# A change to a kernel

A Trainium2 kernel in Tile for eight cores. Each change is traced through the code before it is run; then its result is given, and at the end why.

## The inputs

From the reference program:

~~~python
kernel_name = 'mk_seq_preln_d1_jaxref_r4_629980'
~~~

The reference program's inputs, by name, type and shape, before any split over the cores:

~~~text
L0_attn_hidden_states: bfloat16 [4, 1024, 512]
L0_attn_q_w: bfloat16 [512, 512]
L0_attn_q_b: bfloat16 [512]
L0_attn_k_w: bfloat16 [512, 512]
L0_attn_k_b: bfloat16 [512]
L0_attn_v_w: bfloat16 [512, 512]
L0_attn_v_b: bfloat16 [512]
L0_attn_o_w: bfloat16 [512, 512]
L0_attn_o_b: bfloat16 [512]
L0_ffn_gating_w: bfloat16 [512, 8]
L0_ffn_w1: bfloat16 [8, 512, 2048]
L0_ffn_b1: bfloat16 [8, 2048]
L0_ffn_w2: bfloat16 [8, 2048, 512]
L0_ffn_b2: bfloat16 [8, 512]
~~~

## The kernel

This version passes the check below. Parts that the changes do not touch are left out, as marked.

~~~python
import concourse.bass as bass
import concourse.tile as tile
from concourse import mybir
from concourse.libnrt import PhysicalAddress
from concourse.masks import make_identity
from concourse.replica_groups import logical_to_physical_core_id
BF = mybir.dt.bfloat16
F32 = mybir.dt.float32
I32 = mybir.dt.int32
U32 = mybir.dt.uint32
ALU = mybir.AluOpType
ACT = mybir.ActivationFunctionType
AX = mybir.AxisListType
P = 128
NC = 8
ALL = [list(range(8))]
CAP = 1280
NT = CAP // P
ROUNDS = [(0, 512), (512, 896), (896, 1152), (1152, 1280)]
LAST = ROUNDS[3][0]
ENG = mybir.EngineType
def input_shard_spec():
    core = ("core_a", "core_b", "hbm")
    return {
        "L0_attn_hidden_states": (("core_a", "core_b"), "hbm", None),
        "L0_ffn_w1": (core, None, None),
        "L0_ffn_b1": (core, None),
        "L0_ffn_w2": (core, None, None),
        "L0_ffn_b2": (core, None),
    }
def _peer(arm, r):
    return logical_to_physical_core_id(arm.logical - arm.logical % NC + r, arm.node_id_4)
def kernel(tc, ins, outs):
# ... lines 34 to 37 left out
    with ExitStack() as ctx:
        sb = ctx.enter_context(tc.sbuf_pool(name="sb", bufs=1))
# ... lines 40 to 42 left out
        at = at_cm.__enter__()
        ps = ctx.enter_context(tc.psum_pool(name="ps", bufs=6))
        ps2 = ctx.enter_context(tc.psum_pool(name="ps2", bufs=2))
        pid_v = nc.vector.partition_id()
        ctx.enter_context(tc.manual_schedule(engines={ENG.PE, ENG.DVE, ENG.Activation}))
        fin_all = sb.tile([P, 4, 8, 512], BF, name="fin_all")
        x_sb = at.tile([P, 4, 512], BF, name="x_sb")
        nc.sync.dma_start(out=x_sb[:], in_=x_in[0].rearrange("(i p) d -> p i d", p=P))
        kb1 = at.tile([2, 512], BF, name="kb1")
        nc.vector.memset(kb1[:], 1.0)
        wnat = {}
        wn_all = at.tile([P, 4, 4, 512], BF, name="wn_all")
        def load_w(n):
            wnat[n] = wn_all[:, len(wnat)]
            nc.sync.dma_start(
                out=wnat[n], in_=ins[f"L0_attn_{n}_w"][:, :].rearrange("(o p) d -> p o d", p=P))
# ... lines 59 to 61 left out
        vb = at.tile([P, 512], BF, name="vb")
        nc.sync.dma_start(out=vb[:], in_=ins["L0_attn_v_b"][:].unsqueeze(0).broadcast_to([P, 512]))
        load_w("q")
        qb_bf = sb.tile([P, 4], BF, name="qb_bf")
        nc.sync.dma_start(out=qb_bf[:], in_=ins["L0_attn_q_b"][:].rearrange("(m p) -> p m", p=P))
        gw = sb.tile([P, 4, 8], BF, name="gw")
        nc.sync.dma_start(out=gw[:], in_=ins["L0_ffn_gating_w"][:, :].rearrange("(c p) e -> p c e", p=P))
        ob_bf = sb.tile([P, 4], BF, name="ob_bf")
        nc.sync.dma_start(out=ob_bf[:], in_=ins["L0_attn_o_b"][:].rearrange("(m p) -> p m", p=P))
        load_w("o")
        obrow = at.tile([1, 512], BF, name="obrow")
        nc.sync.dma_start(out=obrow[:], in_=ins["L0_attn_o_b"][:].unsqueeze(0))
        b1_bf = sb.tile([P, 16], BF, name="b1_bf")
        nc.sync.dma_start(out=b1_bf[:], in_=ins["L0_ffn_b1"][0].rearrange("(m p) -> p m", p=P))
        b2_bf = sb.tile([P, 512], BF, name="b2_bf")
        nc.sync.dma_start(out=b2_bf[:], in_=ins["L0_ffn_b2"][:, :].broadcast_to([P, 512]))
        w1 = sb.tile([P, 4, 2048], BF, name="w1")
        nc.sync.dma_start(out=w1[:], in_=ins["L0_ffn_w1"][0].rearrange("(c p) h -> p c h", p=P))
        w2 = sb.tile([P, 16, 512], BF, name="w2")
        ones = sb.tile([P, P], BF, name="ones")
        nc.vector.memset(ones[:], 1.0)
        neghalf = sb.tile([P, 4], F32, name="neghalf")
        nc.vector.memset(neghalf[:], -0.5)
        ident = sb.tile([P, P], BF, name="ident")
        make_identity(nc, ident[:])
        eps6 = sb.tile([P, 1], F32, name="eps6")
        nc.vector.memset(eps6[:], 1e-6)
        neg1 = sb.tile([P, 1], F32, name="neg1")
        nc.vector.memset(neg1[:], -1.0)
        warm = ps2.tile([P, P], F32, name="warm", tag="s")
        for _ in range(28):
            nc.tensor.matmul(warm[:], lhsT=ones[:], rhs=ones[:], start=True, stop=True)
        warm_a = wk.tile([P, 4], F32, name="warm_a")
        nc.scalar.activation(out=warm_a[:], in_=neghalf[:], func=ACT.Exp)
        vaug = at.tile([P, 4, 16, 33], BF, name="vaug")
        nc.vector.memset(vaug[:, :, :, 32:33], 1.0)
        bd = at.tile([P, 4, P], BF, name="bd")
        nc.vector.memset(bd[:], 0.0)
        bdz = at.tile([P, 4, P], BF, name="bdz")
        nc.vector.memset(bdz[:], 0.0)
        ecnt = [0]
        def evac(out_ap, in_ap):
            ecnt[0] += 1
            if ecnt[0] % 2:
                nc.scalar.copy(out=out_ap, in_=in_ap)
            else:
                nc.vector.tensor_copy(out=out_ap, in_=in_ap)
        wT = {}
        def w_transpose(n, engines):
            wT[n] = at.tile([P, 4, 512], BF, name="wT_" + n)
            for c in range(4):
                pt = ps.tile([P, 4, P], BF, name="pt", tag="mm")
                for o in range(4):
                    nc.tensor.transpose(pt[:, o, :], wnat[n][:, o, c * P:(c + 1) * P], ident[:])
                if engines[c] == "a":
                    nc.scalar.copy(out=wT[n][:, c, :], in_=pt[:].rearrange("p a b -> p (a b)"))
                else:
                    nc.vector.tensor_copy(out=wT[n][:, c, :], in_=pt[:].rearrange("p a b -> p (a b)"))
        xrT = at.tile([P, 4, 512], BF, name="xrT")
        xnT = at.tile([P, 4, 512], BF, name="xnT")
        xns = [at.tile([P, 512], BF, name=f"xn{i}") for i in range(4)]
        mv1 = sb.tile([P, 4, 2], F32, name="mv1")
        ve1 = sb.tile([P, 4], F32, name="ve1")
        rs1 = sb.tile([P, 4], F32, name="rs1")
        def st1(i):
            st = wk.tile([P, 6], F32, name="ln_st")
            nc.vector.bn_stats(out=st[:], in_=x_sb[:, i, :])
            nc.vector.bn_aggr(out=mv1[:, i, :], in_=st[:])
        def rstd(rs, ve, mv, i, n):
            nc.vector.tensor_scalar(out=ve[:, i:i + n], in0=mv[:, i:i + n, 1], scalar1=1e-5, scalar2=None, op0=ALU.add)
            nc.gpsimd.tensor_tensor(out=rs[:, i:i + n], in0=ve[:, i:i + n], in1=neghalf[:, 0:n], op=ALU.pow)
        def xn1(i):
            nc.vector.tensor_scalar(out=xns[i][:], in0=x_sb[:, i, :], scalar1=mv1[:, i, 0:1], scalar2=rs1[:, i:i + 1],
                                    op0=ALU.subtract, op1=ALU.mult)
        def xt(i, src, dst, e):
            pt = ps.tile([P, 4, P], BF, name="pt", tag="mm")
            for c in range(4):
                nc.tensor.transpose(pt[:, c, :], src[:, c * P:(c + 1) * P], ident[:])
            if e == "a":
                nc.scalar.copy(out=dst[:, :, i * P:(i + 1) * P], in_=pt[:])
            else:
                nc.vector.tensor_copy(out=dst[:, :, i * P:(i + 1) * P], in_=pt[:])
        for i in range(4):
            xt(i, x_sb[:, i, :], xrT, "a")
        st1(0); rstd(rs1, ve1, mv1, 0, 1); st1(1); rstd(rs1, ve1, mv1, 1, 1)
        xn1(0)
        w_transpose("k", "adad")
        xn1(1); st1(2); rstd(rs1, ve1, mv1, 2, 1); xt(0, xns[0], xnT, "a"); st1(3); rstd(rs1, ve1, mv1, 3, 1)
        xt(1, xns[1], xnT, "a"); xn1(2); xn1(3)
        upper = sb.tile([P, P], BF, name="upper")
        nc.gpsimd.affine_select(out=upper[:], in_=ones[:], pattern=[[1, P]], compare_op=ALU.is_gt,
                                fill=0.0, base=0, channel_multiplier=-1)
        iota_i = sb.tile([P, P], I32, name="iota_i")
        nc.gpsimd.iota(iota_i[:], pattern=[[1, P]], base=0, channel_multiplier=0)
        iota8 = sb.tile([P, 4, 8], F32, name="iota8")
        nc.gpsimd.tensor_copy(out=iota8[:], in_=iota_i[:, 0:8].unsqueeze(1).broadcast_to([P, 4, 8]))
        notfirst = sb.tile([P, 8, 32], F32, name="notfirst")
        nc.gpsimd.memset(notfirst[:], 1.0)
        nc.gpsimd.memset(notfirst[:, :, 0:1], 0.0)
        iota_s = sb.tile([32, CAP], F32, name="iota_s")
        sval = sb.tile([P, NT], F32, name="sval")
        kw = dict(allow_small_or_imprecise_dtypes=True)
        for n0, n1 in ROUNDS[:3]:
            nt = (n1 - n0) // P
            nc.gpsimd.iota(iota_s[:, n0:n1], pattern=[[1, nt], [nt, P]], base=n0, channel_multiplier=0, **kw)
            nc.gpsimd.iota(sval[:, n0 // P:n1 // P], pattern=[[1, nt]], base=n0, channel_multiplier=nt, **kw)
        nc.gpsimd.iota(iota_s[:, LAST:], pattern=[[1, 2], [2, 64]], base=LAST, channel_multiplier=0, **kw)
        for h in range(2):
            nc.gpsimd.iota(sval[64 * h:64 * h + 64, NT - 1:], pattern=[[0, 1]], base=LAST + h, channel_multiplier=2, **kw)
        smax = sb.tile([P, 8], F32, name="smax")
        for g in range(4):
            nc.gpsimd.memset(smax[:, 2 * g:2 * g + 2], float(ROUNDS[g][1] - 1))
        tab = sb.tile([32, 132], BF, name="tab")
        ti = sb.tile([32, 2], I32, name="ti")
        nc.gpsimd.iota(ti[:, 0:1], pattern=[[0, 1]], base=0, channel_multiplier=1)
        qb = sb.tile([P, 4], F32, name="qb")
        nc.gpsimd.tensor_copy(out=qb[:], in_=qb_bf[:])
        qb1 = sb.tile([P, 4], F32, name="qb1")
        nc.gpsimd.tensor_scalar(out=qb1[:], in0=qb[:], scalar1=1.0, scalar2=None, op0=ALU.add)
        b1 = sb.tile([P, 16], F32, name="b1")
        nc.gpsimd.tensor_copy(out=b1[:], in_=b1_bf[:])
        W1s = sb.tile([32, 8, 32], BF, name="W1s")
        own_e = sb.tile([32, 4], BF, name="own_e")
        def consts():
            nc.vector.tensor_scalar(out=ti[:, 1:2], in0=ti[:, 0:1], scalar1=3, scalar2=None, op0=ALU.bitwise_and)
            nc.gpsimd.tensor_copy(out=tab[:, 129:130], in_=ti[:, 1:2])
            nc.vector.tensor_tensor(out=ti[:, 0:1], in0=ti[:, 0:1], in1=ti[:, 1:2], op=ALU.subtract)
            nc.gpsimd.tensor_scalar(out=tab[:, 128:129], in0=ti[:, 0:1], scalar1=128.0, scalar2=None, op0=ALU.mult)
            nc.gpsimd.memset(W1s[:], 0.0)
            nc.vector.tensor_copy(out=own_e[:].unsqueeze(2),
                                  in_=ident[0:32, 0:32].rearrange("k (i e) -> k i e", e=8)[:, :, bass.ds(pid_v, 1)])
            for c in range(8):
                nc.gpsimd.tensor_copy(out=W1s[:, c, 4 * c:4 * c + 4], in_=own_e[:])
        kp = at.tile([P, 4, 512], BF, name="kp", tag="kp")
        obb = at.tile([P, 4, P], BF, name="obb")
        nc.gpsimd.tensor_copy(out=obb[:], in_=ob_bf[:].unsqueeze(2).broadcast_to([P, 4, P]))
        for i in range(4):
            pk = ps.tile([P, 512], F32, name="pk", tag="mm")
            for c in range(4):
                nc.tensor.matmul(pk[:], lhsT=xnT[:, c, i * P:(i + 1) * P], rhs=wT["k"][:, c, :],
                                 start=(c == 0), stop=False)
            nc.tensor.matmul(pk[:], lhsT=ones[0:2, :], rhs=kb1[:], start=False, stop=True)
            e = wk.tile([P, 512], BF, name="elu_e")
            nc.scalar.activation(out=e[:], in_=pk[:], func=ACT.Exp, bias=neg1[:])
            nc.vector.scalar_tensor_tensor(out=kp[:, i, :], in0=e[:], scalar=1.0, in1=pk[:], op0=ALU.min, op1=ALU.max)
            if i == 0:
                w_transpose("v", "aada")
                xt(2, xns[2], xnT, "a"); xt(3, xns[3], xnT, "d")
            if i == 1:
                consts()
            pv = ps.tile([P, 512], F32, name="pv", tag="mm")
            for c in range(4):
                nc.tensor.matmul(pv[:], lhsT=xnT[:, c, i * P:(i + 1) * P], rhs=wT["v"][:, c, :],
                                 start=(c == 0), stop=(c == 3))
            nc.vector.tensor_tensor(out=vaug[:, i, :, 0:32], in0=pv[:].rearrange("p (h e) -> p h e", h=16),
                                    in1=vb[:].rearrange("p (h e) -> p h e", h=16), op=ALU.add)
        w_transpose("q", "adad")
        kv = at.tile([32, 16 * 33], BF, name="kv")
        for g in range(2):
            pkv = ps2.tile([32, 8, 33], F32, name="pkv", tag="s")
            for h in range(8):
                hh = g * 8 + h
                for i in range(4):
                    nc.tensor.matmul(pkv[:, h, :], lhsT=kp[:, i, hh * 32:(hh + 1) * 32], rhs=vaug[:, i, hh, :],
                                     start=(i == 0), stop=(i == 3))
            nc.vector.tensor_copy(out=kv[:, g * 264:(g + 1) * 264], in_=pkv[:].rearrange("p a b -> p (a b)"))
        kv_all = at.tile([32, 8, 16 * 33], BF, name="kv_all")
        with tc.collective(replica_groups=ALL, shared_outs=[kv_all[:]], sems=1) as cc:
            inc = cc.remote_dma_broadcast_einops(kv_all[:], kv[:], remote_sem=cc.sems[0], repeat="R p f -> S p R f")
            cc.wait_inc(cc.sems[0], inc, acquire=[kv_all[:]])
        pgs = ps2.tile([P, 8], F32, name="pgs", tag="s")
        for c in range(4):
            nc.tensor.matmul(pgs[:], lhsT=ones[:], rhs=gw[:, c, :], start=(c == 0), stop=(c == 3))
        gmean = at.tile([P, 8], F32, name="gmean")
        nc.vector.tensor_scalar(out=gmean[:], in0=pgs[:], scalar1=1.0 / 512, scalar2=None, op0=ALU.mult)
        gwf = at.tile([P, 4, 8], F32, name="gwf")
        nc.vector.tensor_tensor(out=gwf[:], in0=gw[:], in1=gmean[:].unsqueeze(1).broadcast_to([P, 4, 8]), op=ALU.subtract)
        gwc = [at.tile([P, 4, 8], BF, name=f"gwc{j}") for j in range(2)]
        nc.vector.tensor_copy(out=gwc[0][:], in_=gwf[:])
        nc.vector.tensor_tensor(out=gwc[1][:], in0=gwf[:], in1=gwc[0][:], op=ALU.subtract)
        qpT = at.tile([P, 4, 512], BF, name="qpT")
        for m in range(4):
            pq = ps.tile([P, 512], F32, name="pq", tag="mm")
            for c in range(4):
                nc.tensor.matmul(pq[:], lhsT=wT["q"][:, c, m * P:(m + 1) * P], rhs=xnT[:, c, :],
                                 start=(c == 0), stop=(c == 3))
            e = wk.tile([P, 512], BF, name="elu_e")
            nc.scalar.activation(out=e[:], in_=pq[:], func=ACT.Exp, bias=qb[:, m:m + 1])
            e1 = wk.tile([P, 512], BF, name="elu_r")
            nc.vector.tensor_scalar(out=e1[:], in0=e[:], scalar1=1.0, scalar2=None, op0=ALU.min)
            nc.vector.scalar_tensor_tensor(out=qpT[:, m, :], in0=pq[:], scalar=qb1[:, m:m + 1], in1=e1[:],
                                           op0=ALU.add, op1=ALU.max)
        nc.scalar.dma_start(out=w2[:], in_=ins["L0_ffn_w2"][0].rearrange("(c p) d -> p c d", p=P))
        w_transpose("o", "adad")
        pwg = ps2.tile([P, 4, 8], F32, name="pwg", tag="s")
        for c in range(4):
            for j in range(2):
                for o in range(4):
                    nc.tensor.matmul(pwg[:, c, :], lhsT=wnat["o"][:, o, c * P:(c + 1) * P], rhs=gwc[j][:, o, :],
                                     start=(j == 0 and o == 0), stop=(j == 1 and o == 3))
        wgs = [at.tile([P, 4, 8], BF, name=f"wg{j}") for j in range(2)]
        nc.vector.tensor_copy(out=wgs[0][:], in_=pwg[:])
        nc.vector.tensor_tensor(out=wgs[1][:], in0=pwg[:], in1=wgs[0][:], op=ALU.subtract)
        plx = ps2.tile([P, 5, 8], F32, name="plx", tag="s")
        for i in range(5):
            for j in range(2):
                for c in range(4):
                    nc.tensor.matmul(plx[:, i, :], lhsT=obb[:, c, :] if i == 4 else xrT[:, c, i * P:(i + 1) * P],
                                     rhs=gwc[j][:, c, :], start=(j == 0 and c == 0), stop=(j == 1 and c == 3))
        lgx = at.tile([P, 5, 8], F32, name="lgx")
        nc.vector.tensor_copy(out=lgx[:], in_=plx[:])
        nc.vector.tensor_tensor(out=lgx[:, 0:4], in0=lgx[:, 0:4], in1=lgx[:, 4:5].broadcast_to([P, 4, 8]), op=ALU.add)
        kvs = at.tile([32, 4, 4, 33], F32, name="kvs")
        pair = pid_v // 2
        kv_pair = kv_all[:].rearrange("p (a b) f -> p a b f", b=2)
        nc.vector.tensor_tensor(out=kvs[:].rearrange("p a b c -> p (a b c)").unsqueeze(1),
                                in0=kv_pair[:, bass.ds(pair, 1), 0, :],
                                in1=kv_pair[:, bass.ds(pair, 1), 1, :], op=ALU.add)
        for r in range(4):
            nc.vector.tensor_copy(out=bd[32 * r:32 * r + 32, :, 32 * r:32 * r + 32], in_=kvs[:, :, r, 0:32])
            nc.scalar.copy(out=bdz[32 * r:32 * r + 32, :, 32 * r:32 * r + 32],
                           in_=kvs[:, :, r, 32:33].broadcast_to([32, 4, 32]))
        aT = at.tile([P, 4, 512], BF, name="aT", tag="kp")
        xnb = at.tile([P, 4, 512], BF, name="xnb")
        pk = sb.tile([P, 4, 262], I32, name="pk")
        mv2 = sb.tile([P, 4, 2], F32, name="mv2")
        rs2 = sb.tile([P, 4], F32, name="rs2")
        ve2 = sb.tile([P, 4], F32, name="ve2")
        zs = at.tile([P, 2, 512], F32, name="zs", tag="wT_k")
        mx = sb.tile([P, 4, 8], F32, name="mx")
        mi = sb.tile([P, 4, 8], U32, name="mi")
        nm = sb.tile([P, 4], F32, name="nm")
        nmr = sb.tile([P, 4], F32, name="nmr")
        Xall = nc.dram_tensor("Xall", [8, P, 4, 512], BF)
        nz = [ps.tile([P, 512], F32, name=f"nz{j}", tag="mm") for j in range(2)]
        nz += [ps2.tile([P, 512], F32, name=f"nz{j}", tag="s") for j in (2, 3)]
        def heads(m):
            pn, pz = nz[2 * (m % 2)], nz[2 * (m % 2) + 1]
            nc.tensor.matmul(pz[:], lhsT=bdz[:, m, :], rhs=qpT[:, m, :], start=True, stop=True)
            nc.tensor.matmul(pn[:], lhsT=bd[:, m, :], rhs=qpT[:, m, :], start=True, stop=True)
            zz = zs[:, m % 2, :]
            nc.scalar.activation(out=zz, in_=pz[:], func=ACT.Identity, bias=eps6[:])
            nc.vector.reciprocal(out=zz, in_=zz)
            nc.vector.tensor_tensor(out=aT[:, m, :], in0=pn[:], in1=zz, op=ALU.mult)
        heads(0); heads(1)
        po_t = [ps.tile([P, 512], F32, name="po", tag="mm") for i in range(4)]
        for i in range(4):
            nc.tensor.matmul(po_t[i][:], lhsT=ones[0:1, :], rhs=obrow[:], start=True, stop=False)
            nc.tensor.matmul(po_t[i][:], lhsT=ident[:], rhs=x_sb[:, i, :], start=False, stop=False)
        def oproj(m):
            for i in range(4):
                nc.tensor.matmul(po_t[i][:], lhsT=aT[:, m, i * P:(i + 1) * P], rhs=wT["o"][:, m, :],
                                 start=False, stop=(m == 3))
        def stat2(i):
            st = wk.tile([P, 6], F32, name="ln_st")
            nc.vector.bn_stats(out=st[:], in_=po_t[i][:])
            nc.vector.bn_aggr(out=mv2[:, i, :], in_=st[:])
        def rs_2(i):
            nc.vector.tensor_scalar(out=nm[:, i:i + 2], in0=mv2[:, i:i + 2, 0], scalar1=-1.0, scalar2=None, op0=ALU.mult)
            rstd(rs2, ve2, mv2, i, 2)
            nc.gpsimd.tensor_tensor(out=nmr[:, i:i + 2], in0=nm[:, i:i + 2], in1=rs2[:, i:i + 2], op=ALU.mult)
        def xn2(i):
            nc.scalar.activation(out=xnb[:, i, :], in_=po_t[i][:], func=ACT.Identity, scale=rs2[:, i:i + 1],
                                 bias=nmr[:, i:i + 1])
        def s6(i):
            nc.scalar.copy(out=pk[:].bitcast(BF)[:, i, 0:512], in_=po_t[i][:])
        oproj(0); heads(2); oproj(1); heads(3); oproj(2); oproj(3)
        plg = ps2.tile([P, 4, 8], F32, name="plg", tag="s")
        for i in range(4):
            for j in range(2):
                for c in range(4):
                    nc.tensor.matmul(plg[:, i, :], lhsT=aT[:, c, i * P:(i + 1) * P], rhs=wgs[j][:, c, :],
                                     start=(j == 0 and c == 0), stop=(j == 1 and c == 3))
        stat2(0); stat2(1); rs_2(0); xn2(0); xn2(1)
        lg = sb.tile([P, 4, 8], F32, name="lg")
        nc.vector.tensor_tensor(out=lg[:], in0=plg[:], in1=lgx[:, 0:4], op=ALU.add)
        for i in range(4):
            nc.vector.max(out=mx[:, i, :], in_=lg[:, i, :])
        for i in range(4):
            nc.vector.max_index(out=mi[:, i, :], in_max=mx[:, i, :], in_values=lg[:, i, :])
        mif = sb.tile([P, 4, 2], F32, name="mif")
        nc.vector.tensor_copy(out=mif[:], in_=mi[:, :, 0:2])
        ohb = sb.tile([P, 2, 4, 8], F32, name="ohb")
        nc.vector.tensor_tensor(out=ohb[:], in0=iota8[:].unsqueeze(1).broadcast_to([P, 2, 4, 8]),
                                in1=mif[:].rearrange("p i k -> p k i").unsqueeze(3).broadcast_to([P, 2, 4, 8]), op=ALU.is_equal)
        oh = [ohb[:, 0], ohb[:, 1]]
        sel = sb.tile([P, 32], BF, name="sel")
        nc.vector.tensor_tensor(out=sel[:].rearrange("p (i e) -> p i e", i=4), in0=oh[0], in1=oh[1], op=ALU.add)
        pst = ps2.tile([32, P], BF, name="pst", tag="s")
        nc.tensor.transpose(pst[:], sel[:], ident[:])
        cumT = sb.tile([32, P], BF, name="cumT")
        nc.vector.tensor_tensor_scan(out=cumT[:], data0=ones[0:32, :], data1=pst[:], initial=0.0, op0=ALU.mult, op1=ALU.add)
        cum_all = sb.tile([32, 8, P], BF, name="cum_all")
        stat2(2); stat2(3); rs_2(2); xn2(2); xn2(3)
        md = sb.tile([P, 4, 8], F32, name="md")
        nc.vector.tensor_tensor(out=md[:], in0=mx[:], in1=mx[:, :, 0:1].broadcast_to([P, 4, 8]), op=ALU.subtract)
        nc.vector.tensor_tensor(out=md[:], in0=md[:], in1=rs2[:].unsqueeze(2).broadcast_to([P, 4, 8]), op=ALU.mult)
        W2s = sb.tile([32, 8, 32], BF, name="W2s")
        nc.vector.tensor_tensor_scan(out=W2s[:].rearrange("p a b -> p (a b)"),
                                     data0=notfirst[0:32].rearrange("p a b -> p (a b)"),
                                     data1=W1s[:].rearrange("p a b -> p (a b)"), initial=0.0, op0=ALU.mult, op1=ALU.add)
        nc.vector.tensor_tensor(out=W2s[:], in0=W2s[:], in1=W1s[:], op=ALU.subtract)
        for i in range(4):
            s6(i)
        ex = sb.tile([P, 4, 8], F32, name="ex")
        nc.scalar.activation(out=ex[:], in_=md[:], func=ACT.Exp)
        ssum = sb.tile([P, 4], F32, name="ssum")
        nc.vector.tensor_reduce(out=ssum[:], in_=ex[:], axis=AX.X, op=ALU.add)
        rsum = sb.tile([P, 4], F32, name="rsum")
        nc.vector.reciprocal(out=rsum[:], in_=ssum[:])
        g = sb.tile([P, 4, 2], F32, name="g")
        nc.vector.tensor_tensor(out=g[:], in0=ex[:, :, 0:2], in1=rsum[:].unsqueeze(2).broadcast_to([P, 4, 2]), op=ALU.mult)
        gs = sb.tile([P, 4], F32, name="gs")
        nc.vector.tensor_reduce(out=gs[:], in_=g[:], axis=AX.X, op=ALU.add)
        nc.vector.tensor_scalar(out=gs[:], in0=gs[:], scalar1=1e-8, scalar2=None, op0=ALU.add)
        gr = sb.tile([P, 4], F32, name="gr")
        nc.vector.reciprocal(out=gr[:], in_=gs[:])
        wgt = sb.tile([P, 4, 2], F32, name="wgt")
# ... lines 380 to 391 left out
        pbase = ps2.tile([32, 1], F32, name="pbase", tag="s")
        for c in range(8):
            nc.tensor.matmul(pbase[:], lhsT=W2s[:, c, :], rhs=cum_all[:, c, 127:128], start=(c == 0), stop=(c == 7))
        ptab = ps2.tile([32, 128], F32, name="ptab", tag="s")
        for c in range(8):
            nc.tensor.matmul(ptab[:], lhsT=W1s[:, c, :], rhs=cum_all[:, c, :], start=(c == 0), stop=(c == 7))
        bT = sb.tile([32, 1], F32, name="bT")
        nc.vector.tensor_copy(out=bT[:], in_=pbase[:])
        bTi = sb.tile([32, 2], I32, name="bTi")
        nc.vector.tensor_copy(out=bTi[:, 0:1], in_=pbase[:])
        nc.scalar.copy(out=tab[:, 0:128], in_=ptab[:])
        eT = sb.tile([32, 1], F32, name="eT")
# ... lines 404 to 407 left out
        ohT = sb.tile([32, CAP], BF, name="ohT")
        geT = sb.tile([32, CAP], BF, name="geT")
        grow = sb.tile([P, NT], I32, name="grow")
        IG = ((0, 1), (1, 4), (4, 7), (7, 10))
        pxs = {}
        def idx1(q):
            t0, t1 = IG[q]
            cs = slice(t0 * P, t1 * P)
            nc.vector.tensor_scalar(out=geT[:, cs], in0=iota_s[:, cs], scalar1=bT[:], scalar2=None, op0=ALU.is_ge)
            nc.vector.scalar_tensor_tensor(out=ohT[:, cs], in0=iota_s[:, cs], scalar=eT[:], in1=geT[:, cs],
                                           op0=ALU.is_lt, op1=ALU.mult)
            px = ps.tile([P, 3, 132], F32, name="px", tag="mm")
            for t in range(t0, t1):
                nc.tensor.matmul(px[:, t - t0, :], lhsT=ohT[:, t * P:(t + 1) * P], rhs=tab[:], start=True, stop=True)
            pxs[q] = px
        def idx2(q):
# ... lines 424 to 426 left out
            rr = wk.tile([P, 3], F32, name="rr")
            nc.vector.tensor_reduce(out=rr[:, 0:n], in_=px[:, 0:n, 130:132], axis=AX.X, op=ALU.add)
            f = wk.tile([P, 3], F32, name="fr")
            nc.vector.tensor_reduce(out=f[:, 0:n], in_=px[:, 0:n, 128:130], axis=AX.X, op=ALU.add)
            nc.vector.tensor_tensor(out=rr[:, 0:n], in0=sval[:, t0:t1], in1=rr[:, 0:n], op=ALU.subtract)
            cn = wk.tile([P, 3], F32, name="cn")
            for j in range(n):
                junk = wk.tile([P, P], BF, name="junk")
# ... lines 435 to 438 left out
        def keep_warm(n):
            pw = ps.tile([P, 512], F32, name="pw", tag="mm")
            for _ in range(n):
                nc.tensor.matmul(pw[:, 0:P], lhsT=ones[:], rhs=ones[:], start=True, stop=True)
# ... lines 443 to 448 left out
        for T in range(NT):
            xg = ff.tile([P, 512], BF, name=f"xg{T}")
# ... lines 451 to 453 left out
        xT = ff.tile([P, 4, CAP], BF, name="xT")
        hT = ff.tile([P, 16, CAP], BF, name="hT")
        y = ff.tile([P, NT, 512], BF, name="y")
        X1all = nc.dram_tensor("X1all", [8, P, 4, 262], I32)
        Y = nc.dram_tensor("Yall", [8, CAP, 512], BF)
        Yr = Y[:, :, :].rearrange("r s d -> (r s) d")
        YA = [Y[:, n0:n1, :].rearrange("r (p t) d -> r p (t d)", p=P) for n0, n1 in ROUNDS[:3]]
        YB = Y[:, LAST:CAP, :].rearrange("r (q h) d -> r q (h d)", h=2)
        of = out[:, :, :].rearrange("b s d -> (b s) d").rearrange("(g j p) d -> p g j d", p=P, j=8)
        pc = ff.tile([P, 4, 2, 260], I32, name="pc")
        rowc = sb.tile([P, 4, 2, 2], I32, name="rowc")
        wc = sb.tile([P, 4, 2, 2], F32, name="wc")
        ylast = ff.tile([64, 2, 512], BF, name="ylast")
        pid_s = nc.sync.partition_id()
        def tr(T):
            pt = ps.tile([P, 4, P], BF, name="pt", tag="mm")
            for d in range(4):
                nc.tensor.transpose(pt[:, d, :], xgs[T][:, d * P:(d + 1) * P], ident[:])
            evac(xT[:, :, T * P:(T + 1) * P], pt[:])
        def ffn1(n0, n1, only=""):
            n = n1 - n0
            for hc in range(16):
                ph = ps.tile([P, 512], F32, name="ph", tag="mm")
                for d in range(4):
                    nc.tensor.matmul(ph[:, 0:n], lhsT=w1[:, d, hc * P:(hc + 1) * P], rhs=xT[:, d, n0:n1],
                                     start=(d == 0), stop=(d == 3))
                if hc % 2 or only == "a":
                    nc.scalar.activation(out=hT[:, hc, n0:n1], in_=ph[:, 0:n], func=ACT.Relu, bias=b1[:, hc:hc + 1])
                else:
                    nc.vector.tensor_scalar(out=hT[:, hc, n0:n1], in0=ph[:, 0:n], scalar1=b1[:, hc:hc + 1], scalar2=0.0,
                                            op0=ALU.add, op1=ALU.max)
        def ffn2(t):
            py = ps.tile([P, 512], F32, name="py", tag="mm")
            if t == NT - 1:
                nc.tensor.matmul(py[:], lhsT=ones[0:1, :], rhs=b2_bf[0:1, :], start=True, stop=False)
            for hc in range(16):
                nc.tensor.matmul(py[:], lhsT=hT[:, hc, t * P:(t + 1) * P], rhs=w2[:, hc, :],
                                 start=(hc == 0 and t < NT - 1), stop=(hc == 15))
            if t < NT - 1:
                nc.vector.tensor_tensor(out=y[:, t, :], in0=py[:], in1=b2_bf[:], op=ALU.add)
            else:
                nc.vector.tensor_copy(out=ylast[:, 0, :], in_=py[0:64, :])
                nc.scalar.copy(out=ylast[:, 1, :], in_=py[64:128, :])
        for g in range(4):
            for j in range(0, 8, 2):
                nc.gpsimd.memset(fin_all[:, g, j:j + 2], 0.0)
        dmask = sb.tile([32, 8, 8, 4], BF, name="dmask")
        nc.vector.tensor_tensor(
            out=dmask[:],
            in0=ident[0:32, 0:32].rearrange("k (i e) -> k e i", e=8).unsqueeze(2).broadcast_to([32, 8, 8, 4]),
            in1=cum_all[:, :, 127:128].rearrange("k c o -> k o c").unsqueeze(3).broadcast_to([32, 8, 8, 4]), op=ALU.mult)
        tr(0); ffn1(0, P, "a")
        ptot = ps2.tile([P, 256], F32, name="ptot", tag="s")
        nc.tensor.matmul(ptot[:], lhsT=ones[0:32, :], rhs=dmask[:].rearrange("k e c i -> k (e c i)"), start=True, stop=True)
        cum = sb.tile([P, 8, 32], F32, name="cum")
        nc.vector.tensor_tensor_scan(out=cum[:].rearrange("p a b -> p (a b)"), data0=notfirst[:].rearrange("p a b -> p (a b)"),
                                     data1=ptot[:], initial=0.0, op0=ALU.mult, op1=ALU.add)
        base = sb.tile([P, 8, 32], F32, name="base")
        nc.vector.tensor_tensor(out=base[:].rearrange("p a b -> p (a b)"), in0=cum[:].rearrange("p a b -> p (a b)"),
                                in1=ptot[:], op=ALU.subtract)
        ppos = ps2.tile([P, 32], F32, name="ppos", tag="s")
        nc.tensor.matmul(ppos[:], lhsT=upper[:], rhs=sel[:], start=True, stop=True)
        slo = sb.tile([P, 4, 8], F32, name="slo")
        nc.vector.tensor_copy(out=slo[:], in_=base[:, :, bass.ds(pid_v * 4, 4)].rearrange("p e i -> p i e"))
        nc.vector.tensor_tensor(out=slo[:], in0=slo[:], in1=ppos[:].rearrange("p (i e) -> p i e", e=8), op=ALU.add)
        slot = sb.tile([P, 4, 2], F32, name="slot")
        for k in range(2):
            tmp = sb.tile([P, 4, 8], F32, name=f"sltmp{k}")
            nc.vector.tensor_tensor(out=tmp[:], in0=slo[:], in1=oh[k], op=ALU.mult)
            nc.vector.tensor_reduce(out=slot[:, :, k], in_=tmp[:], axis=AX.X, op=ALU.add)
        valid = sb.tile([P, 4, 2], F32, name="valid")
        nc.vector.tensor_scalar(out=valid[:], in0=slot[:], scalar1=float(CAP), scalar2=None, op0=ALU.is_lt)
        nc.vector.tensor_tensor(out=wgt[:], in0=wgt[:], in1=valid[:], op=ALU.mult)
        scap = sb.tile([P, 1], F32, name="scap")
        nc.vector.tensor_copy(out=scap[:], in_=smax[:, bass.ds(pid_v, 1)])
        for cap, c0 in ((scap[:], 256), (float(CAP - 1), 260)):
            sm = sb.tile([P, 4, 2], F32, name=f"sm{c0}")
# ... lines 531 to 533 left out
        late = sb.tile([P, 3, 8], F32, name="late")
# ... lines 535 to 537 left out
        flag = sb.tile([P, 1], F32, name="flag")
        nc.vector.tensor_reduce(out=flag[:], in_=late[:].rearrange("p g e -> p (g e)"), axis=AX.X, op=ALU.add)
        flag_i = sb.tile([P, 1], I32, name="flag_i")
        nc.vector.tensor_copy(out=flag_i[:], in_=flag[:])
        nc.vector.tensor_copy(out=pk[:].bitcast(F32)[:, :, 258:260], in_=wgt[:])
        with tc.collective(replica_groups=ALL, shared_outs=[X1all[:, :, :, :], Y[:, :, :], fin_all[:]], sems=10) as cc:
            def send_y(g):
                t0, t1 = ROUNDS[g][0] // P, ROUNDS[g][1] // P
                if g < 3:
                    cc.remote_dma_broadcast_einops(YA[g],
                                                   y[:, t0:t1, :].rearrange("p t d -> p (t d)"),
                                                   remote_sem=cc.sems[1 + g], repeat="R p f -> S R p f",
                                                   local_sem=cc.sems[9])
                else:
                    cc.remote_dma_broadcast_einops(YB, ylast[:].rearrange("p t d -> p (t d)"),
                                                   remote_sem=cc.sems[1 + g], repeat="R p f -> S R p f",
                                                   local_sem=cc.sems[9])
            def wait_y(g):
                t0, t1 = ROUNDS[g][0] // P, ROUNDS[g][1] // P
                cc.wait_inc(cc.sems[1 + g], 16, acquire=[YA[g] if g < 3 else YB])
            gts, fins = {}, {}
            def unpack():
                nc.gpsimd.tensor_copy(out=rowc[:], in_=pc[:, :, :, 256:258])
                nc.gpsimd.tensor_copy(out=wc[:], in_=pc[:].bitcast(F32)[:, :, :, 258:260])
            def gather(g, which=((0, 0), (0, 1), (1, 0), (1, 1))):
                for i, k in which:
                    gk = gp.tile([P, 512], BF, name=f"gk{i}{k}", bufs=1)
                    nc.gpsimd.indirect_dma_start(out=gk[:], out_offset=None, in_=Yr,
                                                 in_offset=bass.IndirectOffsetOnAxis(ap=rowc[:, g, i, k:k + 1], axis=0))
                    gts[g, i, k] = gk
            def combine(g, rows=(0, 1)):
                if 0 in rows:
                    fins[g] = gp.tile([P, 2, 512], BF, name="fin", bufs=2)
                fin = fins[g]
                for i in rows:
                    acc = gp.tile([P, 512], F32, name="acc", bufs=2)
                    nc.vector.scalar_tensor_tensor(out=acc[:], in0=gts[g, i, 0][:], scalar=wc[:, g, i, 0:1],
                                                   in1=pc[:].bitcast(BF)[:, g, i, 0:512], op0=ALU.mult, op1=ALU.add)
                    nc.vector.scalar_tensor_tensor(out=fin[:, i, :], in0=gts[g, i, 1][:], scalar=wc[:, g, i, 1:2], in1=acc[:],
                                                   op0=ALU.mult, op1=ALU.add)
            def send_fin(g):
                fin = fins[g]
                for arm in tc.SwitchCoreId([ENG.Pool], n=128):
                    me = arm.logical % NC
                    if me < 4:
                        pa = PhysicalAddress.from_phys(_peer(arm, 0), node_id=arm.node_id_4)
                        cc.remote_dma(fin_all[:, g, 2 * me:2 * me + 2, :], fin[:], remote_sem=cc.sems[5 + g],
                                      pid=pa.pnc, routing_id=pa.rid, dma_engine_mask=0xFFFF)
                    if me == 0:
                        cc.wait_inc(cc.sems[5 + g], 64, acquire=[fin_all[:, g]])
            def store(g):
                for j in range(8):
                    nc.sync.dma_start(out=of[:, g, j, :], in_=fin_all[:, g, j])
# ... lines 591 to 626 left out
            store(2); store(3)
            cc.wait_inc(cc.sems[9], 4 * nc.gpsimd.remote_dma_broadcast_local_sem_inc,
                        acquire_for_writing=[y[:], ylast[:]], block_collective=True)
        with tc.If(nc.values_load(flag_i[0:1, 0:1], engines=[ENG.Pool, ENG.DVE, ENG.SP], min_val=0, max_val=24) != 0):
            for t in range(32):
                pf = gp.tile([P, 262], I32, name="pf", bufs=1)
                nc.sync.dma_start(out=pf[:], in_=X1all[t // 4, :, t % 4, :])
                rf = gp.tile([P, 2], I32, name="rf", bufs=2)
                nc.gpsimd.tensor_copy(out=rf[:], in_=pf[:, 260:262])
                gt = []
                for k in range(2):
                    gk = gp.tile([P, 512], BF, name=f"gk{t % 2}{k}", bufs=1)
# ... lines 639 to 641 left out
                acc = gp.tile([P, 512], F32, name="acc", bufs=2)
                nc.vector.scalar_tensor_tensor(out=acc[:], in0=gt[0][:], scalar=pf[:].bitcast(F32)[:, 258:259],
                                               in1=pf[:].bitcast(BF)[:, 0:512], op0=ALU.mult, op1=ALU.add)
                fin = gp.tile([P, 512], BF, name="finf", bufs=1)
# ... lines 646 to 649 left out
~~~

## The check

Each version is built for the chip and then run in the instruction-level simulator with its race detector on. The run must end, and the outputs must be finite and agree with the reference within bounds. A version can fail by a data race, a semaphore race, a deadlock, NaN or inf, wrong values, a read of memory that it has not written, or a refusal by the build. The simulator fills memory that was never written with NaN and refuses most reads of bytes that still belong to an earlier tile. Tile gives a tile its slot at its first write; tiles of one tag take their slots in the order in which the code first writes them, while other ready work may be reordered; a deadlock over slots is found when the kernel is built. The race detector takes semaphore waits and drains, with what follows from them, as order. Queue order serves between TensorE's matmuls and transposes, except in the row-tile case below; on another engine it does not order a compute instruction's write after an earlier compute instruction's read, whatever the distance. It also counts as data races, when nothing orders them, two engines on one PSUM bank and 32-partition quadrant, reads included; two matmuls from different row tiles of one tiling mode into one bank and quadrant; and two Pool instructions in which different Q7 cores both read or both write the same 16 partitions, the cores being counted from each operand's start partition. A wait on an engine's compute instruction covers its earlier compute instructions. Most reads of SBUF or PSUM bytes last written under another tensor's name are refused, padding included.

## Change 1, to the kernel above

~~~diff
--- before.py
+++ after.py
@@ -84,8 +84,6 @@
         nc.vector.memset(neghalf[:], -0.5)
         ident = sb.tile([P, P], BF, name="ident")
         make_identity(nc, ident[:])
-        eps6 = sb.tile([P, 1], F32, name="eps6")
-        nc.vector.memset(eps6[:], 1e-6)
         neg1 = sb.tile([P, 1], F32, name="neg1")
         nc.vector.memset(neg1[:], -1.0)
         warm = ps2.tile([P, P], F32, name="warm", tag="s")
@@ -97,8 +95,8 @@
         nc.vector.memset(vaug[:, :, :, 32:33], 1.0)
         bd = at.tile([P, 4, P], BF, name="bd")
         nc.vector.memset(bd[:], 0.0)
-        bdz = at.tile([P, 4, P], BF, name="bdz")
-        nc.vector.memset(bdz[:], 0.0)
+        bdk = at.tile([P, 64], BF, name="bdk")
+        nc.vector.memset(bdk[:], 0.0)
         ecnt = [0]
         def evac(out_ap, in_ap):
             ecnt[0] += 1
@@ -117,6 +115,8 @@
                     nc.scalar.copy(out=wT[n][:, c, :], in_=pt[:].rearrange("p a b -> p (a b)"))
                 else:
                     nc.vector.tensor_copy(out=wT[n][:, c, :], in_=pt[:].rearrange("p a b -> p (a b)"))
+        pool_order = tc.manual_schedule(engines={ENG.Pool})
+        pool_order.__enter__()
         xrT = at.tile([P, 4, 512], BF, name="xrT")
         xnT = at.tile([P, 4, 512], BF, name="xnT")
         xns = [at.tile([P, 512], BF, name=f"xn{i}") for i in range(4)]
@@ -141,13 +141,12 @@
                 nc.scalar.copy(out=dst[:, :, i * P:(i + 1) * P], in_=pt[:])
             else:
                 nc.vector.tensor_copy(out=dst[:, :, i * P:(i + 1) * P], in_=pt[:])
-        for i in range(4):
-            xt(i, x_sb[:, i, :], xrT, "a")
+        xt(0, x_sb[:, 0, :], xrT, "a"); xt(1, x_sb[:, 1, :], xrT, "a")
         st1(0); rstd(rs1, ve1, mv1, 0, 1); st1(1); rstd(rs1, ve1, mv1, 1, 1)
-        xn1(0)
-        w_transpose("k", "adad")
-        xn1(1); st1(2); rstd(rs1, ve1, mv1, 2, 1); xt(0, xns[0], xnT, "a"); st1(3); rstd(rs1, ve1, mv1, 3, 1)
-        xt(1, xns[1], xnT, "a"); xn1(2); xn1(3)
+        w_transpose("k", "aaaa")
+        xn1(0); st1(2); rstd(rs1, ve1, mv1, 2, 1); xn1(1)
+        xt(0, xns[0], xnT, "d"); xt(1, xns[1], xnT, "a")
+        st1(3); rstd(rs1, ve1, mv1, 3, 1); xn1(2); xn1(3)
         upper = sb.tile([P, P], BF, name="upper")
         nc.gpsimd.affine_select(out=upper[:], in_=ones[:], pattern=[[1, P]], compare_op=ALU.is_gt,
                                 fill=0.0, base=0, channel_multiplier=-1)
@@ -182,6 +181,13 @@
         nc.gpsimd.tensor_copy(out=b1[:], in_=b1_bf[:])
         W1s = sb.tile([32, 8, 32], BF, name="W1s")
         own_e = sb.tile([32, 4], BF, name="own_e")
+        selh = at.tile([32, 4, P], BF, name="selh")
+        obb = at.tile([P, 4, P], BF, name="obb")
+        nc.gpsimd.tensor_copy(out=obb[:], in_=ob_bf[:].unsqueeze(2).broadcast_to([P, 4, P]))
+        def clear_fin(g):
+            for j in range(0, 8, 2):
+                nc.gpsimd.memset(fin_all[:, g, j:j + 2], 0.0)
+        clear_fin(0); clear_fin(1)
         def consts():
             nc.vector.tensor_scalar(out=ti[:, 1:2], in0=ti[:, 0:1], scalar1=3, scalar2=None, op0=ALU.bitwise_and)
             nc.gpsimd.tensor_copy(out=tab[:, 129:130], in_=ti[:, 1:2])
@@ -193,8 +199,6 @@
             for c in range(8):
                 nc.gpsimd.tensor_copy(out=W1s[:, c, 4 * c:4 * c + 4], in_=own_e[:])
         kp = at.tile([P, 4, 512], BF, name="kp", tag="kp")
-        obb = at.tile([P, 4, P], BF, name="obb")
-        nc.gpsimd.tensor_copy(out=obb[:], in_=ob_bf[:].unsqueeze(2).broadcast_to([P, 4, P]))
         for i in range(4):
             pk = ps.tile([P, 512], F32, name="pk", tag="mm")
             for c in range(4):
@@ -206,9 +210,15 @@
             nc.vector.scalar_tensor_tensor(out=kp[:, i, :], in0=e[:], scalar=1.0, in1=pk[:], op0=ALU.min, op1=ALU.max)
             if i == 0:
                 w_transpose("v", "aada")
-                xt(2, xns[2], xnT, "a"); xt(3, xns[3], xnT, "d")
+                xt(2, xns[2], xnT, "d"); xt(3, xns[3], xnT, "a")
             if i == 1:
                 consts()
+            if i >= 2:
+                xt(i, x_sb[:, i, :], xrT, "a")
+            if i == 2:
+                nc.vector.tensor_tensor(out=selh[:].rearrange("k m (r e) -> k (m r) e", r=4),
+                                        in0=ident[0:32, 0:16].unsqueeze(2).broadcast_to([32, 16, 32]),
+                                        in1=ident[0:32, 16:32].unsqueeze(2).broadcast_to([32, 16, 32]), op=ALU.add)
             pv = ps.tile([P, 512], F32, name="pv", tag="mm")
             for c in range(4):
                 nc.tensor.matmul(pv[:], lhsT=xnT[:, c, i * P:(i + 1) * P], rhs=wT["v"][:, c, :],
@@ -229,6 +239,7 @@
         with tc.collective(replica_groups=ALL, shared_outs=[kv_all[:]], sems=1) as cc:
             inc = cc.remote_dma_broadcast_einops(kv_all[:], kv[:], remote_sem=cc.sems[0], repeat="R p f -> S p R f")
             cc.wait_inc(cc.sems[0], inc, acquire=[kv_all[:]])
+        clear_fin(2); clear_fin(3)
         pgs = ps2.tile([P, 8], F32, name="pgs", tag="s")
         for c in range(4):
             nc.tensor.matmul(pgs[:], lhsT=ones[:], rhs=gw[:, c, :], start=(c == 0), stop=(c == 3))
@@ -252,7 +263,7 @@
             nc.vector.scalar_tensor_tensor(out=qpT[:, m, :], in0=pq[:], scalar=qb1[:, m:m + 1], in1=e1[:],
                                            op0=ALU.add, op1=ALU.max)
         nc.scalar.dma_start(out=w2[:], in_=ins["L0_ffn_w2"][0].rearrange("(c p) d -> p c d", p=P))
-        w_transpose("o", "adad")
+        w_transpose("o", "aaaa")
         pwg = ps2.tile([P, 4, 8], F32, name="pwg", tag="s")
         for c in range(4):
             for j in range(2):
@@ -260,8 +271,6 @@
                     nc.tensor.matmul(pwg[:, c, :], lhsT=wnat["o"][:, o, c * P:(c + 1) * P], rhs=gwc[j][:, o, :],
                                      start=(j == 0 and o == 0), stop=(j == 1 and o == 3))
         wgs = [at.tile([P, 4, 8], BF, name=f"wg{j}") for j in range(2)]
-        nc.vector.tensor_copy(out=wgs[0][:], in_=pwg[:])
-        nc.vector.tensor_tensor(out=wgs[1][:], in0=pwg[:], in1=wgs[0][:], op=ALU.subtract)
         plx = ps2.tile([P, 5, 8], F32, name="plx", tag="s")
         for i in range(5):
             for j in range(2):
@@ -269,8 +278,6 @@
                     nc.tensor.matmul(plx[:, i, :], lhsT=obb[:, c, :] if i == 4 else xrT[:, c, i * P:(i + 1) * P],
                                      rhs=gwc[j][:, c, :], start=(j == 0 and c == 0), stop=(j == 1 and c == 3))
         lgx = at.tile([P, 5, 8], F32, name="lgx")
-        nc.vector.tensor_copy(out=lgx[:], in_=plx[:])
-        nc.vector.tensor_tensor(out=lgx[:, 0:4], in0=lgx[:, 0:4], in1=lgx[:, 4:5].broadcast_to([P, 4, 8]), op=ALU.add)
         kvs = at.tile([32, 4, 4, 33], F32, name="kvs")
         pair = pid_v // 2
         kv_pair = kv_all[:].rearrange("p (a b) f -> p a b f", b=2)
@@ -279,35 +286,56 @@
                                 in1=kv_pair[:, bass.ds(pair, 1), 1, :], op=ALU.add)
         for r in range(4):
             nc.vector.tensor_copy(out=bd[32 * r:32 * r + 32, :, 32 * r:32 * r + 32], in_=kvs[:, :, r, 0:32])
-            nc.scalar.copy(out=bdz[32 * r:32 * r + 32, :, 32 * r:32 * r + 32],
-                           in_=kvs[:, :, r, 32:33].broadcast_to([32, 4, 32]))
+            nc.scalar.copy(out=bdk[32 * r:32 * r + 32, r:r + 61:20].unsqueeze(2), in_=kvs[:, :, r, 32:33])
         aT = at.tile([P, 4, 512], BF, name="aT", tag="kp")
         xnb = at.tile([P, 4, 512], BF, name="xnb")
         pk = sb.tile([P, 4, 262], I32, name="pk")
         mv2 = sb.tile([P, 4, 2], F32, name="mv2")
         rs2 = sb.tile([P, 4], F32, name="rs2")
         ve2 = sb.tile([P, 4], F32, name="ve2")
-        zs = at.tile([P, 2, 512], F32, name="zs", tag="wT_k")
         mx = sb.tile([P, 4, 8], F32, name="mx")
         mi = sb.tile([P, 4, 8], U32, name="mi")
         nm = sb.tile([P, 4], F32, name="nm")
         nmr = sb.tile([P, 4], F32, name="nmr")
         Xall = nc.dram_tensor("Xall", [8, P, 4, 512], BF)
         nz = [ps.tile([P, 512], F32, name=f"nz{j}", tag="mm") for j in range(2)]
-        nz += [ps2.tile([P, 512], F32, name=f"nz{j}", tag="s") for j in (2, 3)]
+        def numer(m):
+            nc.tensor.matmul(nz[2 * (m % 2)][:], lhsT=bd[:, m, :], rhs=qpT[:, m, :], start=True, stop=True)
         def heads(m):
             pn, pz = nz[2 * (m % 2)], nz[2 * (m % 2) + 1]
-            nc.tensor.matmul(pz[:], lhsT=bdz[:, m, :], rhs=qpT[:, m, :], start=True, stop=True)
-            nc.tensor.matmul(pn[:], lhsT=bd[:, m, :], rhs=qpT[:, m, :], start=True, stop=True)
-            zz = zs[:, m % 2, :]
-            nc.scalar.activation(out=zz, in_=pz[:], func=ACT.Identity, bias=eps6[:])
-            nc.vector.reciprocal(out=zz, in_=zz)
-            nc.vector.tensor_tensor(out=aT[:, m, :], in0=pn[:], in1=zz, op=ALU.mult)
-        heads(0); heads(1)
+            nc.tensor.matmul(pz[:], lhsT=selh[:, m, :], rhs=rzT[:].rearrange("k i t -> k (i t)"), start=True, stop=True)
+            nc.scalar.copy(out=rzs[:, m % 2, :], in_=pz[:])
+            nc.vector.tensor_tensor(out=aT[:, m, :], in0=pn[:], in1=rzs[:, m % 2, :], op=ALU.mult)
+        rzs = at.tile([P, 2, 512], F32, name="rzs", tag="wT_k")
+        pzn = ps2.tile([P, 4, 16], F32, name="pzn", tag="s")
+        for i in range(4):
+            for m in range(4):
+                nc.tensor.matmul(pzn[:, i, :], lhsT=qpT[:, m, i * P:(i + 1) * P], rhs=bdk[:, 16 * m:16 * m + 16],
+                                 start=(m == 0), stop=(m == 3))
+        zn = at.tile([P, 4, 16], F32, name="zn")
+        nc.vector.tensor_scalar(out=zn[:], in0=pzn[:], scalar1=1e-6, scalar2=None, op0=ALU.add)
+        rz = at.tile([P, 4, 16], F32, name="rz")
+        nc.vector.reciprocal(out=rz[:], in_=zn[:])
+        rzb = at.tile([P, 4, 2, 16], BF, name="rzb")
+        nc.vector.tensor_copy(out=rzb[:, :, 0, :], in_=rz[:])
+        nc.vector.tensor_tensor(out=rzb[:, :, 1, :], in0=rz[:], in1=rzb[:, :, 0, :], op=ALU.subtract)
+        numer(0)
         po_t = [ps.tile([P, 512], F32, name="po", tag="mm") for i in range(4)]
-        for i in range(4):
+        def po_init(i):
             nc.tensor.matmul(po_t[i][:], lhsT=ones[0:1, :], rhs=obrow[:], start=True, stop=False)
             nc.tensor.matmul(po_t[i][:], lhsT=ident[:], rhs=x_sb[:, i, :], start=False, stop=False)
+        po_init(0); po_init(1)
+        prT = ps2.tile([32, 4, P], BF, name="prT", tag="s")
+        for i in range(4):
+            nc.tensor.transpose(prT[:, i, :], rzb[:, i].rearrange("p j h -> p (j h)"), ident[:])
+        rzT = at.tile([32, 4, P], BF, name="rzT")
+        nc.vector.tensor_copy(out=rzT[:], in_=prT[:])
+        nc.vector.tensor_copy(out=wgs[0][:], in_=pwg[:])
+        nc.vector.tensor_tensor(out=wgs[1][:], in0=pwg[:], in1=wgs[0][:], op=ALU.subtract)
+        nc.vector.tensor_copy(out=lgx[:], in_=plx[:])
+        nc.vector.tensor_tensor(out=lgx[:, 0:4], in0=lgx[:, 0:4], in1=lgx[:, 4:5].broadcast_to([P, 4, 8]), op=ALU.add)
+        nz += [ps2.tile([P, 512], F32, name=f"nz{j}", tag="s") for j in (2, 3)]
+        heads(0); numer(1); heads(1); po_init(2); po_init(3)
         def oproj(m):
             for i in range(4):
                 nc.tensor.matmul(po_t[i][:], lhsT=aT[:, m, i * P:(i + 1) * P], rhs=wT["o"][:, m, :],
@@ -325,7 +353,7 @@
                                  bias=nmr[:, i:i + 1])
         def s6(i):
             nc.scalar.copy(out=pk[:].bitcast(BF)[:, i, 0:512], in_=po_t[i][:])
-        oproj(0); heads(2); oproj(1); heads(3); oproj(2); oproj(3)
+        oproj(0); numer(2); heads(2); oproj(1); numer(3); heads(3); oproj(2); oproj(3)
         plg = ps2.tile([P, 4, 8], F32, name="plg", tag="s")
         for i in range(4):
             for j in range(2):
@@ -333,6 +361,7 @@
                     nc.tensor.matmul(plg[:, i, :], lhsT=aT[:, c, i * P:(i + 1) * P], rhs=wgs[j][:, c, :],
                                      start=(j == 0 and c == 0), stop=(j == 1 and c == 3))
         stat2(0); stat2(1); rs_2(0); xn2(0); xn2(1)
+        pool_order.__exit__(None, None, None)
         lg = sb.tile([P, 4, 8], F32, name="lg")
         nc.vector.tensor_tensor(out=lg[:], in0=plg[:], in1=lgx[:, 0:4], op=ALU.add)
         for i in range(4):
@@ -494,9 +523,6 @@
             else:
                 nc.vector.tensor_copy(out=ylast[:, 0, :], in_=py[0:64, :])
                 nc.scalar.copy(out=ylast[:, 1, :], in_=py[64:128, :])
-        for g in range(4):
-            for j in range(0, 8, 2):
-                nc.gpsimd.memset(fin_all[:, g, j:j + 2], 0.0)
         dmask = sb.tile([32, 8, 8, 4], BF, name="dmask")
         nc.vector.tensor_tensor(
             out=dmask[:],
~~~

### Trace

1. Diff in order.
   - `eps6` goes; `bdz` becomes `bdk` [128, 64] BF, zeroed by DVE.
   - `pool_order` adds Pool to the manual schedule, until after `xn2(1)`.
   - `xt`, `w_transpose("k")` and `xn1` are reordered; `xt(2)` and `xt(3)` of `xrT` move into the key loop.
   - `selh` is new; `obb` moves earlier; the `fin_all` memsets move up as `clear_fin`.
   - `w_transpose("o")` evacuates on ACT only.
   - The DVE reads of `pwg` (`wgs`) and `plx` (`lgx`) move below the `prT` copy.
   - `bdk` gets four strided ACT copies; `zs` gives way to `rzs` in tag "wT_k".
   - `pzn` and `prT` are new ps2 tiles of tag "s"; `nz2` and `nz3` are created later.
   - `numer`, `heads` and `po_init` are split and interleaved.

2. `eps6`: its only printed user was the Identity activation in `heads`, which is replaced. The new `+1e-6` is the immediate in `zn`. No printed line names `eps6` or `bdz` any more.

3. `bdk` indices. `bdk[32r:32r+32, r:r+61:20]` gives columns r, r+20, r+40, r+60.
   - For r=0: 0, 20, 40, 60. For r=3: 3, 23, 43, 63, with stop 64.
   - Column 20m+r equals 16m + (4m+r), which is head 4m+r inside block m.
   - `kvs[:, :, r, 32:33]` is [32, 4, 1], and `.unsqueeze(2)` on the output gives the same shape.
   - Other columns are zero from the memset, so `pzn[:, i, h]` summed over m gives each head's denominator. Values are right.

4. `selh`. For k below 16, `ident[0:32, 0:16]` is one where k = 4m+r; for k from 16 to 31 the second term is one at k-16. So `selh` repeats the high and low halves of `rz` over 32 lanes each. Both inputs start at partition 0, so no quadrant mismatch arises on DVE. `rzb` flattened over (j h) is 32 wide, and its transpose is [32, 128] per i, which fits `prT` (1 KiB per partition). The Trainium skill's PSUM page says a transpose writes 2-byte slots in pairs; runs of 128 at aligned starts are safe.

5. `xrT` and the new order. `xrT` columns 256–511 are written at i=2 and i=3 of the key loop, before `plx` reads them. `xns[0]` and `xns[1]` are written by `xn1` before their `xt`. `xns[2]` and `xns[3]` are written before the i=0 trip uses them. Columns of `xnT` for i=2 are written at i=0. Nothing is read unwritten.

6. Pool order. The Pool sequence is `rstd` pows, iotas, `obb`, `clear_fin(0)` and `(1)`, `consts` parts, the kv collective, `clear_fin(2)` and `(3)`, then the `rs_2` ops. Does a Pool instruction wait for something that needs a later Pool one? `consts` needs DVE's `ti` and `own_e`, which precede the kv copies in DVE order. The collective needs `kv`, which depends on none of the later Pool work. No cycle there. `fin_all` is still cleared before the collective that shares it.

7. `rzs` in tag "wT_k": 2·512·4 = 4096 bytes, equal to wT_k's 4·512·2 = 4096. The last reader of `wT["k"]` is the key matmuls, long before `heads(0)`. `heads` uses `rzT` and `rzs` as closures, and both are assigned before the first call. This closes.

8. Tag "mm" (6 slots). At the end `nz0`, `nz1` and four `po` tiles make six. First writes run `nz0`, po0, po1, `nz1`, po2, po3. Earlier `pt` and `pq` tiles are evacuated by ACT or DVE before then in their queues. Six live tiles fit.

9. Tag "s" (`ps2`, `bufs=2`). First writes in code order after the two `pkv` tiles: `pgs`, `pwg`, `plx`, `pzn`, `prT`, `nz2`, `nz3`, `plg`.
   - `pkv` g=0 in slot A, g=1 in B; both are freed by the `kv` copies.
   - `pgs` takes A, freed by `gmean`, which DVE runs before `gwf`.
   - `pwg` takes B. `plx` takes A after `gmean`.
   - `pzn` now needs A or B.

   What frees B? Both reads of `pwg`: `nc.vector.tensor_copy(out=wgs[0][:], in_=pwg[:])` and the subtraction after it. What frees A? `nc.vector.tensor_copy(out=lgx[:], in_=plx[:])`. In the old code these stood right after `pwg` and `plx`, ahead of the `kvs` work.

10. Where do those reads now stand in DVE order? After `kvs` and `bd`, the new order is `zn` (reads `pzn`), `rz`, two `rzb` ops, `nc.vector.tensor_copy(out=rzT[:], in_=prT[:])`, and only then `wgs[0]`, `wgs[1]`, `lgx`. DVE is in `manual_schedule(engines={ENG.PE, ENG.DVE, ENG.Activation})`, so it keeps code order.
    - `zn` waits for the `pzn` matmuls.
    - Those matmuls need a slot of "s", held by `pwg` and `plx`.
    - Both are released only by `wgs` and `lgx`, which sit behind `zn` on DVE.

    This is a closed cycle: PE waits for DVE, DVE waits for PE.

11. Could another slot or order break it? The pool line `ps2 = ... bufs=2` is printed and unchanged, and 6 + 2 already fills the eight banks. PE is in the manual schedule too, so `pzn` is not written before `pwg`, and a tag keeps its order anyway. The one escape is for the inner `manual_schedule(engines={ENG.Pool})` to suspend the outer set, letting DVE move the ready `wgs` and `lgx` copies ahead of `zn`. The printed lines read as adding Pool, and the reordering of DVE by hand all through this region assumes that the order is kept.

12. `prT` would need a third place as well: even with `pzn` placed and read by `zn`, it waits for a slot while `pwg` and `plx` may still be held, but `pzn`'s slot would then be free. So the cycle is met first at `pzn`. Later `nz2` and `nz3` follow the reads and would be fine.

13. Weighing. Values, indices, spaces and Pool order close. The slot cycle at `pzn` (three live tiles, two slots, the releases behind the waiter on one ordered queue) is certain under kept DVE order and would be found at the build. The forecast is a deadlock over slots of tag "s".

Verdict before the run: it deadlocks (chance of passing: 5 in 100).

### Result

The version deadlocked.

~~~text
concourse.bass_interp.DeadlockException: Deadlock detected!
Tile pzn_736 (needed by I-737, InstMatmult from kernel.py::313) is waiting for a slot of tag 's' of pool 'ps2' (bufs=2); all of that tag's slots are held by plx_671, pwg_636.
If the tiles on a line above must be live at the same time, raise bufs= for their tag or give some of them another tag.
Core 0, ins I-738, InstMatmult from kernel.py::313 deadlocked waiting for instruction I-737, InstMatmult from kernel.py::313 to start in instruction I-738
Core 0, ins I-739, InstMatmult from kernel.py::313 deadlocked waiting for instruction I-738, InstMatmult from kernel.py::313 to start in instruction I-739
Core 0, ins I-744, InstMatmult from kernel.py::313 deadlocked waiting for instruction I-740, InstMatmult from kernels/tile_own_5
~~~

## Trying a fix

Steps 9 to 11 found this fault. `pzn_736`, first written by I-737, waits while `plx_671` and `pwg_636` hold both slots of `ps2`; their DVE reads stand behind `zn`. A repair must release one slot before `zn`; moving only the `wgs` pair keeps the `lgx` reads late.

~~~diff
--- before.py
+++ after.py
@@ -313,4 +313,6 @@
                 nc.tensor.matmul(pzn[:, i, :], lhsT=qpT[:, m, i * P:(i + 1) * P], rhs=bdk[:, 16 * m:16 * m + 16],
                                  start=(m == 0), stop=(m == 3))
+        nc.vector.tensor_copy(out=wgs[0][:], in_=pwg[:])
+        nc.vector.tensor_tensor(out=wgs[1][:], in0=pwg[:], in1=wgs[0][:], op=ALU.subtract)
         zn = at.tile([P, 4, 16], F32, name="zn")
         nc.vector.tensor_scalar(out=zn[:], in0=pzn[:], scalar1=1e-6, scalar2=None, op0=ALU.add)
@@ -331,6 +333,4 @@
         rzT = at.tile([32, 4, P], BF, name="rzT")
         nc.vector.tensor_copy(out=rzT[:], in_=prT[:])
-        nc.vector.tensor_copy(out=wgs[0][:], in_=pwg[:])
-        nc.vector.tensor_tensor(out=wgs[1][:], in0=pwg[:], in1=wgs[0][:], op=ALU.subtract)
         nc.vector.tensor_copy(out=lgx[:], in_=plx[:])
         nc.vector.tensor_tensor(out=lgx[:, 0:4], in0=lgx[:, 0:4], in1=lgx[:, 4:5].broadcast_to([P, 4, 8]), op=ALU.add)
~~~

The `wgs` reads need only `pwg`, so its slot goes to `pzn`. `zn` then frees that slot for `prT`, while `plx` keeps the other. The `rzT` and `lgx` copies free both for `nz2` and `nz3`, and `plg` follows `heads(3)`. No tile or byte is added by the move. The remaining risk is a fault that the deadlock hid, in the fixed Pool order or in left-out lines. Chance of passing: 84 in 100.

The patched version passed the check.

The run confirms the cure of the slot fault for the check; it was not made on a chip. The patch gives up the late place of the `wgs` pair, so `zn` now follows both reads on DVE; the `lgx` reads stay late. "A repair must release one slot before `zn`" is too strong: by count, `pzn` and `prT` would also fit in tag "mm", which no run tested.

## Why change 1 failed

The deciding rule is that a tile's slot returns only after all its accessors. It comes from Tile. With `bufs=2`, a third tile of the tag then needs one release that does not depend on it, and the manual schedule gave DVE no freedom to move one forward.

Before the change, the `wgs` and `lgx` reads stood directly after the matmuls of `pwg` and `plx`, ahead of the `kvs` work, and no `pzn` existed.

On a chip. The build stops while the instructions are being ordered, so no program exists and nothing reaches a chip.

The trace in hindsight. Steps 9 and 10 decided it: the slot order of tag "s", then the DVE order in which `zn` precedes `wgs` and `lgx`.

Step 12 is false in two clauses: "`prT` would need a third place as well" and "while `pwg` and `plx` may still be held". Its clause that `pzn`'s slot would be free is true and contradicts them; that the cycle is met first at `pzn` is true as well. With two slots, a placed `pzn` means that one of the two is already released, and `pzn`'s own slot is free after `zn`. The patched version passed with `plx` read only after `prT`, which bears this out.

Step 11 left one doubt, a guess that the inner `manual_schedule(engines={ENG.Pool})` might suspend the outer order; the deadlock shows that it gave no way out. Recounted and right: the columns 20m+r in step 3, 4096 bytes in step 7, six "mm" tiles in step 8. Steps 9 and 10 rested on no left-out lines; step 2 could speak only for the printed ones.

To carry over. When a change delays the last uses of tiles on an engine kept in code order, or adds a tile of the same tag, list the tag's first writes against `bufs` and check that the release which each tile needs does not sit behind an instruction that needs that tile.
